# Feature-major residual add and output: transposed x2 kept in SBUF, expert sum added straight from PSUM, host-side output transpose

A Trainium2 kernel in raw Bass, reviewed for correctness before it was run.

## The reference

~~~python
import numpy as np
import jax
import jax.numpy as jnp
def _softmax(x, axis=-1):
    return jax.nn.softmax(x, axis=axis)
def _gelu(x):
    return jax.nn.gelu(x, approximate=True)
def _silu(x):
    return jax.nn.silu(x)
def _sigmoid(x):
    return jax.nn.sigmoid(x)
def _layernorm(x, axis=-1, eps=1e-05):
    m = jnp.mean(x, axis=axis, keepdims=True)
    v = jnp.var(x, axis=axis, keepdims=True)
    return (x - m) / jnp.sqrt(v + eps)
def _scatter_add(tgt, idx, src, axis=0):
    return tgt.at[idx].add(src)
def _segment_sum(src, seg, n):
    return jax.ops.segment_sum(src, seg, n)
kernel_name = 'mk_seq_preln_d1_jaxref_r8_404764'
def setup_inputs(seed: int=0):
    np.random.seed(seed)
    _w = jnp.asarray
    def _L0_attn_setup():
        import jax, jax.numpy as jnp
        import numpy as np
        NUM_HEADS = 8
        CHUNK = 64
        def _retention(q, k, v):
            B, Hn, L, DK = q.shape
            DV = v.shape[-1]
            C = CHUNK
            N = L // C
            dt = q.dtype
            gamma = (1.0 - jnp.exp2(-5.0 - jnp.arange(Hn, dtype=jnp.float32))).astype(dt)
            q = q * DK ** (-0.5)
            idx = jnp.arange(C)
            diff = idx[:, None] - idx[None, :]
            D = jnp.where(diff >= 0, gamma[:, None, None] ** diff, 0.0).astype(dt)
            decay_q = (gamma[:, None] ** (idx[None, :] + 1)).astype(dt)
            decay_k = (gamma[:, None] ** (C - 1 - idx[None, :])).astype(dt)
            decay_s = (gamma ** C).astype(dt)
            def to_chunks(x):
                return jnp.moveaxis(x.reshape(B, Hn, N, C, -1), 2, 0)
            qs, ks, vs = map(to_chunks, (q, k, v))
            def step(S, x):
                qc, kc, vc = x
                attn = jnp.einsum('bhid,bhjd->bhij', qc, kc) * D
                o_intra = jnp.einsum('bhij,bhje->bhie', attn, vc)
                o_inter = jnp.einsum('bhid,bhde->bhie', qc * decay_q[None, :, :, None], S)
                S_new = decay_s[None, :, None, None] * S + jnp.einsum('bhjd,bhje->bhde', kc * decay_k[None, :, :, None], vc)
                return (S_new, o_intra + o_inter)
            S0 = jnp.zeros((B, Hn, DK, DV), dt)
            _, o = jax.lax.scan(step, S0, (qs, ks, vs))
            return jnp.moveaxis(o, 0, 2).reshape(B, Hn, L, DV)
        def _xavier(key, fan_in, fan_out, gain=2 ** (-2.5)):
            limit = gain * np.sqrt(6.0 / (fan_in + fan_out))
            return jax.random.uniform(key, (fan_in, fan_out), jnp.float32, -limit, limit)
        key = jax.random.key(seed)
        k0, k1, k2, k3, k4 = jax.random.split(key, 5)
        B, L, D = (2, 512, 128)
        return {'hidden_states': jax.random.normal(k0, (B, L, D), jnp.float32), 'rel_pos': jnp.zeros((1,), jnp.float32), 'Wq': _xavier(k1, D, D), 'Wk': _xavier(k2, D, D), 'Wv': _xavier(k3, D, D), 'Wo': _xavier(k4, D, D)}
    _L0_attn_in = _L0_attn_setup()
    def _L0_ffn_setup():
        import jax, jax.numpy as jnp
        import numpy as np
        TOP_K = 2
        key = jax.random.key(seed)
        kx, kg, k1, k2 = jax.random.split(key, 4)
        B, T, D, E, H = (4, 128, 128, 8, 256)
        x = jax.random.normal(kx, (B, T, D), dtype=jnp.float32)
        Wg = jax.random.normal(kg, (D, E), dtype=jnp.float32) * 0.02
        W1 = jax.random.normal(k1, (E, D, H), dtype=jnp.float32) * 0.02
        W2 = jax.random.normal(k2, (E, H, D), dtype=jnp.float32) * 0.02
        return {'x': x, 'Wg': Wg, 'W1': W1, 'W2': W2}
    _L0_ffn_in = _L0_ffn_setup()
    _d = {'L0_attn_hidden_states': _L0_attn_in['hidden_states'], 'L0_attn_rel_pos': _L0_attn_in['rel_pos'], 'L0_attn_Wq': _L0_attn_in['Wq'], 'L0_attn_Wk': _L0_attn_in['Wk'], 'L0_attn_Wv': _L0_attn_in['Wv'], 'L0_attn_Wo': _L0_attn_in['Wo'], 'L0_ffn_Wg': _L0_ffn_in['Wg'], 'L0_ffn_W1': _L0_ffn_in['W1'], 'L0_ffn_W2': _L0_ffn_in['W2']}
    _x0 = _d['L0_attn_hidden_states']
    _d['L0_attn_hidden_states'] = jax.random.normal(jax.random.fold_in(jax.random.key(seed), 1), (2, 2048, 128), dtype=_x0.dtype)
    del _x0
    return _d
def reference(L0_attn_hidden_states, L0_attn_rel_pos, L0_attn_Wq, L0_attn_Wk, L0_attn_Wv, L0_attn_Wo, L0_ffn_Wg, L0_ffn_W1, L0_ffn_W2):
    def _L0_attn_ref(hidden_states, rel_pos, Wq, Wk, Wv, Wo):
        import jax, jax.numpy as jnp
        import numpy as np
        NUM_HEADS = 8
        CHUNK = 64
        def _retention(q, k, v):
            B, Hn, L, DK = q.shape
            DV = v.shape[-1]
            C = CHUNK
            N = L // C
            dt = q.dtype
            gamma = (1.0 - jnp.exp2(-5.0 - jnp.arange(Hn, dtype=jnp.float32))).astype(dt)
            q = q * DK ** (-0.5)
            idx = jnp.arange(C)
            diff = idx[:, None] - idx[None, :]
            D = jnp.where(diff >= 0, gamma[:, None, None] ** diff, 0.0).astype(dt)
            decay_q = (gamma[:, None] ** (idx[None, :] + 1)).astype(dt)
            decay_k = (gamma[:, None] ** (C - 1 - idx[None, :])).astype(dt)
            decay_s = (gamma ** C).astype(dt)
            def to_chunks(x):
                return jnp.moveaxis(x.reshape(B, Hn, N, C, -1), 2, 0)
            qs, ks, vs = map(to_chunks, (q, k, v))
            def step(S, x):
                qc, kc, vc = x
                attn = jnp.einsum('bhid,bhjd->bhij', qc, kc) * D
                o_intra = jnp.einsum('bhij,bhje->bhie', attn, vc)
                o_inter = jnp.einsum('bhid,bhde->bhie', qc * decay_q[None, :, :, None], S)
                S_new = decay_s[None, :, None, None] * S + jnp.einsum('bhjd,bhje->bhde', kc * decay_k[None, :, :, None], vc)
                return (S_new, o_intra + o_inter)
            S0 = jnp.zeros((B, Hn, DK, DV), dt)
            _, o = jax.lax.scan(step, S0, (qs, ks, vs))
            return jnp.moveaxis(o, 0, 2).reshape(B, Hn, L, DV)
        def _xavier(key, fan_in, fan_out, gain=2 ** (-2.5)):
            limit = gain * np.sqrt(6.0 / (fan_in + fan_out))
            return jax.random.uniform(key, (fan_in, fan_out), jnp.float32, -limit, limit)
        B, L, Dm = hidden_states.shape
        Hd = Dm // NUM_HEADS
        q = (hidden_states @ Wq).reshape(B, L, NUM_HEADS, Hd).transpose(0, 2, 1, 3)
        k = (hidden_states @ Wk).reshape(B, L, NUM_HEADS, Hd).transpose(0, 2, 1, 3)
        v = (hidden_states @ Wv).reshape(B, L, NUM_HEADS, Hd).transpose(0, 2, 1, 3)
        o = _retention(q, k, v)
        o = o.transpose(0, 2, 1, 3).reshape(B, L, Dm)
        return o @ Wo
    def _L0_ffn_ref(x, Wg, W1, W2):
        import jax, jax.numpy as jnp
        import numpy as np
        TOP_K = 2
        B, T, D = x.shape
        E = W1.shape[0]
        logits = jnp.einsum('btd,de->bte', x, Wg)
        probs = jax.nn.softmax(logits, axis=-1)
        top_w, top_i = jax.lax.top_k(probs, TOP_K)
        top_w = top_w / (jnp.sum(top_w, axis=-1, keepdims=True) + 1e-08)
        N = B * T
        oh = jax.nn.one_hot(top_i.reshape(N, TOP_K), E, dtype=x.dtype)
        combine = jnp.sum(oh * top_w.reshape(N, TOP_K)[..., None], axis=1)
        xt = x.reshape(N, D)
        h = jnp.einsum('td,edh->teh', xt, W1)
        h = jnp.square(jax.nn.relu(h))
        y = jnp.einsum('teh,ehd->ted', h, W2)
        out = jnp.einsum('te,ted->td', combine, y)
        return out.reshape(B, T, D)
    x = L0_attn_hidden_states
    x = x + _L0_attn_ref(_layernorm(x, axis=-1), L0_attn_rel_pos, L0_attn_Wq, L0_attn_Wk, L0_attn_Wv, L0_attn_Wo)
    x = x + _L0_ffn_ref(_layernorm(x, axis=-1), L0_ffn_Wg, L0_ffn_W1, L0_ffn_W2)
    return x
_drawn_inputs = setup_inputs
def setup_inputs(seed=0):
    import zlib
    import numpy as np
    out = dict(_drawn_inputs(seed))
    spreads = {}
    factors = {'L0_ffn_Wg': 4.553, 'L0_ffn_W1': 4.373, 'L0_ffn_W2': 4.04}
    for name, (base, spread) in spreads.items():
        noise = np.random.default_rng([zlib.crc32(name.encode()), seed]).standard_normal(out[name].shape)
        drawn = base * np.exp(spread * noise) if base else spread * noise
        out[name] = jnp.asarray(drawn.astype(out[name].dtype))
    for name, factor in factors.items():
        out[name] = (out[name] * factor).astype(out[name].dtype)
    return out
~~~

## The kernel before

This version passed the check below.

Parts that the change does not touch are left out, as marked.

~~~python
from contextlib import ExitStack
import concourse.bass as bass
from concourse import mybir
F32 = mybir.dt.float32
F32R = mybir.dt.float32r
U32 = mybir.dt.uint32
ALU = mybir.AluOpType
ACT = mybir.ActivationFunctionType
AX_X = mybir.AxisListType.X
P = 128
HEADS = 8
DH = P // HEADS
CHUNK = 64
PAIRS = HEADS // 2
PW = 2 * DH
TILE = 512
GROUPS = TILE // P
CHUNKS = TILE // CHUNK
TILES = 8
BATCHES = 2
PER_BATCH = TILES // BATCHES
EXPERTS = 8
TOP = 2
HIDDEN = 256
HALVES = HIDDEN // P
LN_EPS = 1e-5
TOP_EPS = 1e-8
PARTS = 4
PER_PART = EXPERTS // PARTS
DMA = 16
AHEAD = 1
X_RING = 6
XT_RING = 3
X2T_RING = 3
STAT_RING = 4
LAG = 3
SHARED_FROM = 6
C_CENTER = 0
C_FIRST = C_CENTER + P
C_EVEN = C_FIRST
C_ODD = C_EVEN + 1
C_IDENT = C_ODD + 1
C_DQ = C_IDENT + P
C_DK = C_DQ + CHUNK
C_DECAY = C_DK + P
C_SECOND = C_DECAY + HEADS * CHUNK
C_SMASK = C_SECOND
C_SDECAY = C_SMASK + PW
C_IOTA = C_SDECAY + PW * (CHUNKS + 1)
C_ALL = C_IOTA + EXPERTS
def place(s):
    return (s % BATCHES) * PER_BATCH + s // BATCHES
def buffers(s):
    return 1 if s == 1 else 0
def before(s):
    return 0 if s < 2 else 1 if s == 2 else s
def build(nc, x, x_tr, wq, wk, wv, wo, wg, w1, w2, constants, scratch, out):
    x_t = x.rearrange("b (t g p) d -> (b t) p g d", g=GROUPS, p=P)
    out_t = out.rearrange("b (t g p) d -> (b t) p g d", g=GROUPS, p=P)
    row = EXPERTS * TILE
    with ExitStack() as ctx:
        def sb(name, shape, dt=F32):
            return ctx.enter_context(nc.sbuf_tensor(name, shape, dt))
        def sem(name):
            return ctx.enter_context(nc.semaphore(name))
# ... lines 66 to 71 left out
        w2_hi, w2_lo = (sb(n, [P, EXPERTS * HALVES, P], F32R) for n in ("w2_hi", "w2_lo"))
        x_all = sb("x_all", [P, X_RING, GROUPS, P])
        x_t_in = sb("x_t_in", [P, XT_RING, TILE])
        minus_half = sb("minus_half", [P, GROUPS])
        half = sb("half", [P, GROUPS * TOP])
# ... lines 77 to 103 left out
        x_hi = sb("x_hi", [P, X2T_RING, TILE], F32R)
        x_lo = sb("x_lo", [P, X2T_RING, TILE], F32R)
        top = sb("top", [P, GROUPS])
        logit_sum = sb("logit_sum", [P, GROUPS, EXPERTS])
# ... lines 108 to 119 left out
        spread = sb("spread", [P, GROUPS, TOP, EXPERTS])
        combine_r = sb("combine_r", [P, EXPERTS, GROUPS])
        combine_t = sb("combine_t", [EXPERTS * GROUPS, P])
        late = scale[:, 1].rearrange("p e t -> p (e t)")
        w1_in = late[:, 0:EXPERTS * HIDDEN].rearrange("p (e h) -> p e h", h=HIDDEN)
        w2_in = late[:, EXPERTS * HIDDEN:2 * EXPERTS * HIDDEN].rearrange("p (n d) -> p n d", d=P)
        y_t = sb("y_t", [P, GROUPS, P])
        out_sb = sb("out_sb", [P, GROUPS, P])
        zeros = sb("zeros", [P, P])
        table_load = sb("table_load", [P, 1])
        h_ps = ctx.enter_context(nc.psum_tensor("h_ps", [P, 2, HALVES, TILE], F32))
        y_ps = ctx.enter_context(nc.psum_tensor("y_ps", [P, TILE], F32))
        bank = [ctx.enter_context(nc.psum_tensor(f"bank{i}", [P, TILE], F32)) for i in range(3)]
        b0 = (bank[0][:], h_ps[:, 0, 0])
        b1 = (bank[1][:], h_ps[:, 0, 1])
        b2 = (bank[2][:], h_ps[:, 1, 0])
        late_bank = bank[1][:]
        center_bank = (y_ps[:], h_ps[:, 1, 1])
        def v_bank(s):
            return b1[buffers(s)] if s < 2 else b2[0]
        def score_bank(s, pair):
            return (b0, b1, b2, b0)[pair][buffers(s)]
        def chunk_bank(s, c):
            return (b1, b2)[c][buffers(s)]
        def root_bank(s):
            return y_ps[:] if s == 0 else b0[0]
        def sum_bank(f):
            return b2[0] if f == TILES - 2 else y_ps[:]
        ident = cst[:, C_IDENT:C_IDENT + P]
        first_loaded, second_loaded = sem("first_loaded"), sem("second_loaded")
        center_loaded, w_center_done, w_center_ready = sem("center_loaded"), sem("w_center_done"), sem("w_center_ready")
        w1_loaded, w2_loaded, wg_loaded = sem("w1_loaded"), sem("w2_loaded"), sem("wg_loaded")
        piece_done, piece_whole, piece_low = sem("piece_done"), sem("piece_whole"), sem("piece_low")
        w2_high, w2_low = sem("w2_high"), sem("w2_low")
        zeroed, exponents_set, spare_zeroed = sem("zeroed"), sem("exponents_set"), sem("spare_zeroed")
        x_loaded = [sem(f"x_loaded{i}") for i in range(X_RING)]
        x_t_loaded = [sem(f"x_t_loaded{i}") for i in range(XT_RING)]
        norm_step = [sem(f"norm_step{i}") for i in range(2)]
        variance_ready = [sem(f"variance_ready{i}") for i in range(2)]
        rstd_ready = [sem(f"rstd_ready{i}") for i in range(2)]
        precision_ready = sem("precision_ready")
        q_done, k_done, v_done, kt_done = sem("q_done"), sem("k_done"), sem("v_done"), sem("kt_done")
        q_m_ready, q_d_ready, k_t_ready = sem("q_m_ready"), sem("q_d_ready"), sem("k_t_ready")
        k_d_ready, v_z_ready = sem("k_d_ready"), sem("v_z_ready")
        qk_done, attn_ready = sem("qk_done"), sem("attn_ready")
        u_done, update_ready, state_ready = sem("u_done"), sem("update_ready"), sem("state_ready")
        av_done, o_t_ready, wo_done, x2_ready = sem("av_done"), sem("o_t_ready"), sem("wo_done"), sem("x2_ready")
        t2_done, x_hi_ready, x_lo_ready = sem("t2_done"), sem("x_hi_ready"), sem("x_lo_ready")
        router_done, logit_sum_ready, top_ready, shifted_ready, logits_ready, expd_ready = (
            sem("router_done"), sem("logit_sum_ready"), sem("top_ready"), sem("shifted_ready"), sem("logits_ready"),
            sem("expd_ready"))
        choose_step, share_ready, root_ready, spread_ready = (
            sem("choose_step"), sem("share_ready"), sem("root_ready"), sem("spread_ready"))
        combine_ready, root_t_done, root_t_ready, root_stored = (
            sem("combine_ready"), sem("root_t_done"), sem("root_t_ready"), sem("root_stored"))
        scale_loaded = [[sem(f"scale_loaded{i}{j}") for j in range(PARTS)] for i in range(2)]
        h_done, act_s_ready, act_hi_ready, act_f_ready = (
            sem("h_done"), sem("act_s_ready"), sem("act_hi_ready"), sem("act_f_ready"))
        pool_low_ready, dve_low_ready = sem("pool_low_ready"), sem("dve_low_ready")
        y_done = sem("y_done")
        y_t_ready, yt_done, out_ready, out_stored = sem("y_t_ready"), sem("yt_done"), sem("out_ready"), sem("out_stored")
        NORM_STEPS = 2
        CHOOSE_STEPS = 9
        PIECES = 1 + EXPERTS // 2
        UNITS = TILES * EXPERTS
        def chunk_of(ap, c):
            return ap[..., CHUNK * c:CHUNK * (c + 1)]
        def by_expert(ap):
            return ap.unsqueeze(2).to_broadcast([P, GROUPS, EXPERTS])
        def dve_lows(u):
            return max(0, u + 1 - SHARED_FROM * EXPERTS)
        def pool_lows(u):
            return HALVES * (u + 1) - dve_lows(u)
        block = ctx.enter_context(nc.Block())
        @block.sync
        def _(sp):
            def load(s):
                if s >= X_RING:
                    sp.wait_ge(out_ready, s - X_RING + 1)
                sp.dma_start(x_all[:, s % X_RING], x_t[place(s)]).then_inc(x_loaded[s % X_RING], DMA)
            def load_transposed(s):
                if s >= XT_RING:
                    sp.wait_ge(v_done, s - XT_RING + 1)
                sp.dma_start(x_t_in[:, s % XT_RING], x_tr[place(s)]).then_inc(x_t_loaded[s % XT_RING], DMA)
            def scales(s):
                sp.wait_ge(root_t_ready, s + 1)
                if s >= 2:
                    for j in range(PARTS):
                        sp.wait_ge(scale_loaded[s % 2][j], DMA * (s // 2))
                sp.dma_start(scratch[s % 2].rearrange("(r p) -> r p", p=P), combine_t[:]).then_inc(root_stored, DMA)
                sp.wait_ge(root_stored, DMA * (s + 1))
                if s == 0:
                    sp.wait_ge(av_done, 2)
                elif s == 1:
                    sp.wait_ge(piece_low, PIECES)
                    sp.wait_ge(w2_low, 4)
                for j in range(PARTS):
                    if s >= 2:
                        sp.wait_ge(act_s_ready, EXPERTS * (s - 2) + PER_PART * (j + 1))
                    part = slice(j * row // PARTS, (j + 1) * row // PARTS)
                    sp.dma_start(scale[:, s % 2].rearrange("p e n -> p (e n)")[:, part],
                                 scratch[s % 2, part].partition_broadcast(P)).then_inc(scale_loaded[s % 2][j], DMA)
            def store(s):
                sp.wait_ge(out_ready, s + 1)
                sp.dma_start(out_t[place(s)], out_sb[:]).then_inc(out_stored, DMA)
            sp.dma_start(cst[:, C_CENTER:C_FIRST], constants[:, C_CENTER:C_FIRST]).then_inc(center_loaded, DMA)
            for n, w in enumerate((wq, wk, wv)):
                sp.dma_start(w_attn[:, n], w).then_inc(center_loaded, DMA)
            load_transposed(0)
            load(0)
            sp.dma_start(cst[:, C_FIRST:C_SECOND], constants[:, C_FIRST:C_SECOND]).then_inc(first_loaded, DMA)
            load_transposed(1)
            load(1)
            sp.dma_start(cst[:, C_SECOND:], constants[:, C_SECOND:]).then_inc(second_loaded, DMA)
            sp.dma_start(w_attn[:, 3], wo).then_inc(second_loaded, DMA)
            sp.dma_start(wg_in[:], wg).then_inc(wg_loaded, DMA)
            sp.dma_start(w1_in, w1.rearrange("e d h -> d e h")).then_inc(w1_loaded, DMA)
            sp.dma_start(w2_in, w2.rearrange("e (n h) d -> h (e n) d", h=P)).then_inc(w2_loaded, DMA)
            load_transposed(2)
            for s in range(2, AHEAD + 3):
                load(s)
            load_transposed(3)
# ... lines 242 to 251 left out
            store(TILES - 1)
            sp.wait_ge(out_stored, DMA * TILES)
        @block.tensor
        def _(pe):
# ... lines 256 to 258 left out
            def w1_product(f, e):
                u = EXPERTS * f + e
                if u == 0:
                    pe.wait_ge(piece_low, PIECES)
                    pe.wait_ge(x_hi_ready, 1)
                    pe.wait_ge(x_lo_ready, 1)
                    pe.wait_ge(o_t_ready, 2)
                elif u >= 2:
                    if e == 0:
                        pe.wait_ge(x_hi_ready, f + 1)
                        pe.wait_ge(x_lo_ready, f + 1)
                    pe.wait_ge(act_s_ready, u - 1)
                for n in range(HALVES):
                    cols = slice(n * P, (n + 1) * P)
                    h = h_ps[:, u % 2, n]
                    pe.matmul(h, w1_lo[:, e, cols], x_hi[:, f % X2T_RING], start=True, stop=False)
                    pe.matmul(h, w1_hi[:, e, cols], x_lo[:, f % X2T_RING], start=False, stop=False)
                    last = pe.matmul(h, w1_hi[:, e, cols], x_hi[:, f % X2T_RING], start=False, stop=True)
                last.then_inc(h_done, 1)
            def w2_product(u):
                f, e, r = u // EXPERTS, u % EXPERTS, u % 4
                if u == 0:
                    pe.wait_ge(w2_high, 1)
                    pe.wait_ge(w2_low, 4)
                    pe.wait_ge(root_t_ready, 1)
                elif e == 0 and f < TILES - 2:
                    pe.wait_ge(y_t_ready, f)
                elif e == 0:
                    pe.wait_ge(y_t_ready, f - 1)
                    pe.wait_ge(o_t_ready, TILES)
                y = sum_bank(f)
                pe.wait_ge(act_hi_ready, u + 1)
                for n in range(HALVES):
                    pe.matmul(y, w2_lo[:, HALVES * e + n], act_hi[:, r, n], start=(e == 0 and n == 0), stop=False)
                    pe.matmul(y, w2_hi[:, HALVES * e + n], act_hi[:, r, n], start=False, stop=False)
                pe.wait_ge(pool_low_ready, pool_lows(u))
                if dve_lows(u):
                    pe.wait_ge(dve_low_ready, dve_lows(u))
                for n in range(HALVES):
                    last = pe.matmul(y, w2_hi[:, HALVES * e + n], act_lo[:, r, n], start=False,
                                     stop=(e == EXPERTS - 1 and n == HALVES - 1))
                last.then_inc(y_done, 1)
            def center_attention():
                pe.wait_ge(center_loaded, 4 * DMA)
                pe.matmul(b1[0][:, 0:3 * P], cst[:, C_CENTER:C_CENTER + P], w_attn[:, 0:3].rearrange("p n d -> p (n d)"),
                          start=True, stop=True).then_inc(w_center_done, 1)
            def center_piece(i):
                if i == 0:
                    pe.wait_ge(wg_loaded, DMA)
                elif i == 1:
                    pe.wait_ge(w1_loaded, DMA)
                if i >= 2:
                    pe.wait_ge(piece_whole, i - 1)
                whole = wg_in[:] if i == 0 else w1_in[:, 2 * i - 2:2 * i].rearrange("p e h -> p (e h)")
                pe.matmul(center_bank[i % 2][:, 0:whole.shape[1]], cst[:, C_CENTER:C_CENTER + P], whole,
                          start=True, stop=True).then_inc(piece_done, 1)
            def project_qk(s):
                b = buffers(s)
                if s == 0:
                    pe.wait_ge(w_center_ready, 1)
                pe.wait_ge(x_t_loaded[s % XT_RING], DMA * (s // XT_RING + 1))
                if before(s):
                    pe.wait_ge(o_t_ready, before(s))
                if s == 3:
                    pe.wait_ge(root_t_ready, 2)
                elif s >= 4:
                    pe.wait_ge(out_ready, s - 3)
                pe.matmul(b2[b], w_center[:, 0], x_t_in[:, s % XT_RING], start=True, stop=True).then_inc(q_done, 1)
                pe.matmul(b0[b], w_center[:, 1], x_t_in[:, s % XT_RING], start=True, stop=True).then_inc(k_done, 1)
            def project_v(s):
                b = buffers(s)
                if s >= 2:
                    pe.wait_ge(q_d_ready, s + 1)
# ... lines 332 to 335 left out
            def transpose_k(s):
# ... lines 337 to 340 left out
                for g in range(GROUPS):
                    last = pe.transpose(b0[b][:, P * g:P * (g + 1)], k_t[b][:, P * g:P * (g + 1)], ident)
                last.then_inc(kt_done, 1)
            def scores(s, pairs):
# ... lines 345 to 399 left out
            def project_out(s):
                if s == 0:
                    pe.wait_ge(second_loaded, 2 * DMA)
                elif s == 1:
                    pe.wait_ge(logit_sum_ready, 1)
                pe.wait_ge(o_t_ready, s + 1)
                for g in range(GROUPS):
                    last = pe.matmul(late_bank[:, P * g:P * (g + 1)], o_t[buffers(s)][:, g], w_attn[:, 3], start=True, stop=True)
                last.then_inc(wo_done, 1)
            def transpose_x2(s):
                pe.wait_ge(x2_ready, s + 1)
                for g in range(GROUPS):
                    last = pe.transpose(late_bank[:, P * g:P * (g + 1)], x_all[:, s % X_RING, g], ident)
                last.then_inc(t2_done, 1)
            def route(s):
                r = s % X2T_RING
                pe.wait_ge(x_hi_ready, s + 1)
                pe.wait_ge(x_lo_ready, s + 1)
                if s == 0:
                    pe.wait_ge(piece_low, 1)
                parts = wg_parts[:].rearrange("p n e -> p (n e)")
                for g in range(GROUPS):
                    o = late_bank[:, 2 * EXPERTS * g:2 * EXPERTS * (g + 1)]
                    pe.matmul(o, x_lo[:, r, P * g:P * (g + 1)], parts, start=True, stop=False)
                    last = pe.matmul(o, x_hi[:, r, P * g:P * (g + 1)], parts, start=False, stop=True)
                last.then_inc(router_done, 1)
            def transpose_roots(s):
                pe.wait_ge(combine_ready, s + 1)
                if s == 0:
                    pe.wait_ge(piece_whole, PIECES)
                elif s < TILES - 1:
                    pe.wait_ge(attn_ready, PAIRS * (s + 2))
                else:
                    pe.wait_ge(out_ready, s - 2)
                pe.transpose(root_bank(s)[0:EXPERTS * GROUPS, 0:P], combine_r[:].rearrange("p e g -> p (e g)"),
                             ident).then_inc(root_t_done, 1)
            def transpose_y(f):
                pe.wait_ge(y_t_ready, f + 1)
                if f + AHEAD + 1 < TILES:
                    pe.wait_ge(root_t_ready, f + AHEAD + 2)
                else:
                    pe.wait_ge(out_ready, f)
                for g in range(GROUPS):
                    last = pe.transpose(b0[0][:, P * g:P * (g + 1)], y_t[:, g], ident)
                last.then_inc(yt_done, 1)
            def slot(f, n):
                a, p = f + AHEAD + 1, f + AHEAD
                if p < TILES:
                    if n == 0:
                        project_out(p)
                    if n == 2:
                        transpose_x2(p)
                    if n == (5 if a < TILES else 4):
                        route(p)
                    if n == (12 if a < TILES else 13):
                        transpose_roots(p)
                if a < TILES:
# ... lines 457 to 466 left out
                    if n == 11:
                        state_updates(a)
                    if n == 13:
                        outputs_within(a)
                    if n == 14:
                        outputs_before(a)
                if f >= 1 and n == 14:
                    transpose_y(f - 1)
            pe.wait_ge(zeroed, 1)
            keep_warm(8)
            center_attention()
            project_qk(0)
            project_v(0)
            transpose_k(0)
# ... lines 481 to 517 left out
                    if EXPERTS * f + e >= LAG:
                        w2_product(EXPERTS * f + e - LAG)
                    if f >= 1 or e >= 4:
                        slot(f, 2 * e + 1)
            for u in range(UNITS - LAG, UNITS):
                w2_product(u)
            transpose_y(TILES - 1)
        @block.vector
        def _(dve):
            def statistics(s, which):
                r, xs = s % STAT_RING, x_all[:, s % X_RING]
                if which == 0:
                    dve.wait_ge(x_loaded[s % X_RING], DMA * (s // X_RING + 1))
                for g in range(GROUPS):
                    last = nc.vector.bn_stats(stats[:, which, r, g], xs[:, g])
                last.then_inc(norm_step[which], 1)
                dve.wait_ge(norm_step[which], NORM_STEPS * s + 1)
                for g in range(GROUPS):
                    last = nc.vector.bn_aggr(moments[:, which, r, g], stats[:, which, r, g])
                last.then_inc(norm_step[which], 1)
                dve.wait_ge(norm_step[which], NORM_STEPS * s + 2)
                if s >= STAT_RING:
                    dve.wait_ge(rstd_ready[which], s - STAT_RING + 1)
                nc.vector.tensor_scalar(variance[:, which, r], moments[:, which, r, :, 1], LN_EPS, None, ALU.add
                                        ).then_inc(variance_ready[which], 1)
                if which == 0:
# ... lines 544 to 606 left out
            def low_x(s):
                r = s % X2T_RING
                dve.wait_ge(x_hi_ready, s + 1)
                nc.vector.tensor_tensor(x_lo[:, r], late_bank, x_hi[:, r].bitcast(F32), ALU.subtract
                                        ).then_inc(x_lo_ready, 1)
            def shift_logits(s):
                dve.wait_ge(router_done, s + 1)
                l_ps = late_bank[:, 0:2 * GROUPS * EXPERTS].rearrange("p (g n e) -> p g e n", n=2, e=EXPERTS)
                nc.vector.tensor_reduce(logit_sum[:], l_ps, AX_X, ALU.add).then_inc(logit_sum_ready, 1)
                dve.wait_ge(logit_sum_ready, s + 1)
                nc.vector.tensor_reduce(top[:], logit_sum[:], AX_X, ALU.max).then_inc(top_ready, 1)
# ... lines 618 to 625 left out
            def choose(s):
# ... lines 627 to 631 left out
                last.then_inc(choose_step, 1)
                nc.vector.tensor_reduce(total[:], expd[:], AX_X, ALU.add).then_inc(choose_step, 1)
                chosen_step(1)
                for g in range(GROUPS):
# ... lines 636 to 638 left out
                nc.vector.scalar_tensor_tensor(out=denom[:, 0], in0=total[:], scalar=TOP_EPS, in1=best[:, :, 0],
                                               op0=ALU.mult, op1=ALU.add).then_inc(choose_step, 1)
                chosen_step(3)
                nc.vector.tensor_copy(best_f[:], best_at[:, :, 0:TOP]).then_inc(choose_step, 1)
                chosen_step(4)
                nc.vector.tensor_tensor(denom[:, 1], denom[:, 0], best[:, :, 1], ALU.add).then_inc(choose_step, 1)
                iota = cst[:, C_IOTA:C_IOTA + EXPERTS].unsqueeze(1).to_broadcast([P, GROUPS * TOP, EXPERTS])
                chosen_step(5)
# ... lines 647 to 658 left out
            def spread_roots(s):
# ... lines 660 to 668 left out
                nc.vector.tensor_tensor(combine_r[:].rearrange("p e g -> p g e"), spread[:, :, 0], spread[:, :, 1],
                                        ALU.add).then_inc(combine_ready, 1)
            def scale_h(f, e):
                u = EXPERTS * f + e
# ... lines 673 to 679 left out
                nc.vector.scalar_tensor_tensor(
                    out=act_s[:, u % 2], in0=h_ps[:, u % 2], scalar=0.0,
                    in1=scale[:, f % 2, e].unsqueeze(1).to_broadcast([P, HALVES, TILE]),
                    op0=ALU.max, op1=ALU.mult).then_inc(act_s_ready, 1)
            def low(u):
                if u < SHARED_FROM * EXPERTS:
                    return
                dve.wait_ge(act_f_ready, u + 1)
                dve.wait_ge(y_done, u - 3)
                nc.vector.tensor_tensor(act_lo[:, u % 4, 1], act_f[:, u % 2, 1], act_hi[:, u % 4, 1].bitcast(F32),
                                        ALU.subtract).then_inc(dve_low_ready, 1)
            def add_experts(f):
                dve.wait_ge(yt_done, f + 1)
                if f >= 1:
                    dve.wait_ge(out_stored, DMA * f)
                nc.vector.tensor_tensor(out_sb[:], b0[0].rearrange("p (g d) -> p g d", d=P), x_all[:, f % X_RING],
                                        ALU.add).then_inc(out_ready, 1)
            nc.vector.memset(zeros[:], 0.0).then_inc(zeroed, 1)
            nc.vector.memset(v_flat[0], 0.0).then_inc(zeroed, 1)
            nc.vector.memset(update[:], 0.0).then_inc(zeroed, 1)
            dve.wait_ge(zeroed, 3)
            statistics(0, 0)
            dve.wait_ge(first_loaded, DMA)
# ... lines 703 to 730 left out
            for f in range(TILES):
                a, p, u = f + AHEAD + 1, f + AHEAD, EXPERTS * f
                scale_h(f, 0)
                low(u - 1)
                if f >= 1 and p < TILES:
                    add_attention(p)
                scale_h(f, 1)
                low(u)
                if f >= 1 and a < TILES:
                    decay_q(a)
                if f >= 1 and p < TILES:
                    low_x(p)
                    statistics(p, 1)
                scale_h(f, 2)
                low(u + 1)
                if f >= 1 and a < TILES:
                    decay_k(a)
                if p < TILES <= a:
                    shift_logits(p)
                scale_h(f, 3)
                low(u + 2)
                if f >= 1 and a < TILES:
                    shift_logits(p)
                    decay_scores(a, (0, 1))
# ... lines 755 to 769 left out
                scale_h(f, 6)
                low(u + 5)
                if a + 1 < TILES:
                    statistics(a + 1, 0)
                scale_h(f, 7)
                low(u + 6)
                if f >= 1:
                    add_experts(f - 1)
            low(UNITS - 1)
            add_experts(TILES - 1)
        @block.scalar
        def _(act):
            def copy_centered():
                act.wait_ge(w_center_done, 1)
                nc.scalar.copy(w_center[:].rearrange("p n d -> p (n d)"), b1[0][:, 0:3 * P]).then_inc(w_center_ready, 1)
            def high_piece(i):
                act.wait_ge(piece_done, i + 1)
                hi, whole = ((wg_parts[:, 0], wg_in[:]) if i == 0 else
                             (w[:, 2 * i - 2:2 * i].rearrange("p e h -> p (e h)") for w in (w1_hi, w1_in)))
                nc.scalar.copy(hi, center_bank[i % 2][:, 0:hi.shape[1]])
                nc.scalar.copy(whole, center_bank[i % 2][:, 0:hi.shape[1]]).then_inc(piece_whole, 1)
            def high_second():
                act.wait_ge(w2_loaded, DMA)
                nc.scalar.copy(w2_hi[:], w2_in).then_inc(w2_high, 1)
            def mask_q(s):
                b = buffers(s)
# ... lines 796 to 800 left out
            def copy_k(s):
                act.wait_ge(k_done, s + 1)
                nc.scalar.copy(k_t[buffers(s)], b0[buffers(s)]).then_inc(k_t_ready, 1)
            def copy_v(s):
                b = buffers(s)
# ... lines 806 to 816 left out
            def copy_o(s):
# ... lines 818 to 821 left out
                for c in range(2):
                    last = nc.scalar.copy(o_t[b][:, :, c],
                                          chunk_bank(s, c)[:, 0:TILE // 2].rearrange("p (g i) -> p g i", i=CHUNK))
                last.then_inc(o_t_ready, 1)
            def high_x(s):
                act.wait_ge(t2_done, s + 1)
                if s >= X2T_RING:
                    act.wait_ge(h_done, EXPERTS * (s - X2T_RING + 1))
                nc.scalar.copy(x_hi[:, s % X2T_RING], late_bank).then_inc(x_hi_ready, 1)
            def exponentiate(s):
                act.wait_ge(logits_ready, s + 1)
                if s >= 1:
                    act.wait_ge(choose_step, CHOOSE_STEPS * s)
                nc.scalar.activation(expd[:], logits[:], ACT.Exp).then_inc(expd_ready, 1)
            def copy_roots(s):
                act.wait_ge(root_t_done, s + 1)
                if s >= 1:
                    act.wait_ge(root_stored, DMA * s)
                nc.scalar.copy(combine_t[:], root_bank(s)[0:EXPERTS * GROUPS, 0:P]).then_inc(root_t_ready, 1)
            def square_high(u):
                act.wait_ge(act_s_ready, u + 1)
                if u >= 4:
                    act.wait_ge(y_done, u - 3)
                nc.scalar.activation(act_hi[:, u % 4], act_s[:, u % 2], ACT.Square).then_inc(act_hi_ready, 1)
            def square_whole(u):
                if u >= 2:
                    act.wait_ge(pool_low_ready, pool_lows(u - 2))
                    if dve_lows(u - 2):
                        act.wait_ge(dve_low_ready, dve_lows(u - 2))
                nc.scalar.activation(act_f[:, u % 2], act_s[:, u % 2], ACT.Square).then_inc(act_f_ready, 1)
            def square(u):
                square_high(u)
                square_whole(u)
            def copy_y(f):
                act.wait_ge(y_done, EXPERTS * (f + 1))
                if f >= 1:
                    act.wait_ge(yt_done, f)
                nc.scalar.copy(y_t[:].rearrange("p g n -> p (g n)"), sum_bank(f)).then_inc(y_t_ready, 1)
            act.wait_ge(zeroed, 1)
            nc.scalar.activation(table_load[:], zeros[:, 0:1], ACT.Exp)
            act.wait_ge(zeroed, 3)
            copy_centered()
            act.wait_ge(first_loaded, DMA)
            mask_q(0)
# ... lines 866 to 869 left out
            copy_v(1)
            high_piece(0)
            high_piece(1)
            copy_o(0)
            high_piece(2)
            high_x(0)
            high_piece(3)
            high_piece(4)
            exponentiate(0)
            mask_q(2)
            copy_k(2)
            copy_o(1)
            copy_roots(0)
            high_second()
            high_x(1)
            copy_v(2)
            exponentiate(1)
            for f in range(TILES):
                a, p, u = f + AHEAD + 1, f + AHEAD, EXPERTS * f
                if f >= 1 and a < TILES:
                    mask_q(a)
                square(u)
                if f >= 1 and a < TILES:
                    copy_k(a)
                if f >= 1 and p < TILES:
                    high_x(p)
                square(u + 1)
                if f >= 1 and a < TILES:
                    copy_v(a)
                square_high(u + 2)
                if f >= 1:
                    copy_y(f - 1)
                square_whole(u + 2)
                if p < TILES <= a:
                    exponentiate(p)
                square(u + 3)
                if f >= 1 and a < TILES:
                    exponentiate(p)
                square(u + 4)
                square(u + 5)
                if p < TILES:
                    copy_roots(p)
                square(u + 6)
                if a < TILES:
                    copy_o(a)
                square(u + 7)
            copy_y(TILES - 1)
        @block.gpsimd
        def _(pool):
            def root_variance(s, which):
                r = s % STAT_RING
                pool.wait_ge(variance_ready[which], s + 1)
                if s >= STAT_RING:
# ... lines 923 to 931 left out
            def low_piece(i):
                pool.wait_ge(piece_whole, i + 1)
                hi, lo, whole = ((wg_parts[:, 0], wg_parts[:, 1], wg_in[:]) if i == 0 else
                                 (w[:, 2 * i - 2:2 * i].rearrange("p e h -> p (e h)") for w in (w1_hi, w1_lo, w1_in)))
                nc.gpsimd.tensor_tensor(lo, whole, hi.bitcast(F32), ALU.subtract).then_inc(piece_low, 1)
# ... lines 937 to 942 left out
            def low(u):
                pool.wait_ge(act_f_ready, u + 1)
                if u >= 4:
                    pool.wait_ge(y_done, u - 3)
                for n in range(HALVES if u < SHARED_FROM * EXPERTS else 1):
                    nc.gpsimd.tensor_tensor(act_lo[:, u % 4, n], act_f[:, u % 2, n], act_hi[:, u % 4, n].bitcast(F32),
# ... lines 949 to 985 left out
def constant_table():
# ... lines 987 to 994 left out
    t[:, C_DECAY:C_DECAY + HEADS * CHUNK] = np.tile(decay.transpose(1, 0, 2).reshape(CHUNK, -1), (2, 1))
    head = np.arange(P) // DH
    t[:, C_DQ:C_DQ + CHUNK] = gamma[head][:, None] ** (i[None, :] + 1) * DH ** -0.5
    t[:, C_DK:C_DK + P] = np.tile(gamma[head][None, :] ** (CHUNK - 1 - i[:, None]), (2, 1))
    t[:, C_EVEN] = head % 2 == 0
    t[:, C_ODD] = head % 2 == 1
    t[:, C_SMASK:C_SMASK + PW] = (head % 2)[:, None] == (np.arange(PW) // DH)[None, :]
    step = np.where(np.arange(CHUNKS + 1) > 0, gamma[head][:, None] ** CHUNK, 0.0)
    t[:, C_SDECAY:C_SDECAY + PW * (CHUNKS + 1)] = np.tile(step, (1, PW))
    t[:, C_IOTA:C_IOTA + EXPERTS] = np.arange(EXPERTS)
    return t.astype(np.float32)
def kernel(**inputs):
    import numpy as np
    import concourse.bacc as bacc
    from concourse.bass_utils import run_bass_kernel_spmd
    nc = bacc.Bacc("TRN2", target_bir_lowering=False, num_devices=1)
    names = {"x": "L0_attn_hidden_states", "wq": "L0_attn_Wq", "wk": "L0_attn_Wk", "wv": "L0_attn_Wv",
             "wo": "L0_attn_Wo", "wg": "L0_ffn_Wg", "w1": "L0_ffn_W1", "w2": "L0_ffn_W2"}
    arrays = {k: np.ascontiguousarray(inputs[n]) for k, n in names.items()}
    arrays["x_tr"] = np.ascontiguousarray(arrays["x"].reshape(TILES, TILE, P).transpose(0, 2, 1))
    arrays["constants"] = constant_table()
    args = {k: nc.dram_tensor(k, a.shape, F32, kind="ExternalInput").ap() for k, a in arrays.items()}
    scratch = nc.dram_tensor("scratch", (2, EXPERTS * TILE), F32, kind="Internal").ap()
    out = nc.dram_tensor("out", arrays["x"].shape, F32, kind="ExternalOutput").ap()
    build(nc, scratch=scratch, out=out, **args)
    result = run_bass_kernel_spmd(nc, [arrays], core_ids=[0])
    return result.results[0]["out"]
~~~

## The change

The change removes the per-tile transpose of the expert sum back to token order. ScalarE keeps a copy of the transposed residual that is already in `late_bank`, and VectorE adds it directly to the accumulated expert output in PSUM. The result is stored feature-major and the host transposes it back. This saves four PE transposes per tile, frees `b0` earlier, and lets `x_all` slots be reloaded sooner.

~~~diff
--- before.py
+++ after.py
@@ -55,9 +55,8 @@
 def before(s):
     return 0 if s < 2 else 1 if s == 2 else s
 def build(nc, x, x_tr, wq, wk, wv, wo, wg, w1, w2, constants, scratch, out):
     x_t = x.rearrange("b (t g p) d -> (b t) p g d", g=GROUPS, p=P)
-    out_t = out.rearrange("b (t g p) d -> (b t) p g d", g=GROUPS, p=P)
     row = EXPERTS * TILE
     with ExitStack() as ctx:
         def sb(name, shape, dt=F32):
             return ctx.enter_context(nc.sbuf_tensor(name, shape, dt))
@@ -122,10 +121,10 @@
         combine_t = sb("combine_t", [EXPERTS * GROUPS, P])
         late = scale[:, 1].rearrange("p e t -> p (e t)")
         w1_in = late[:, 0:EXPERTS * HIDDEN].rearrange("p (e h) -> p e h", h=HIDDEN)
         w2_in = late[:, EXPERTS * HIDDEN:2 * EXPERTS * HIDDEN].rearrange("p (n d) -> p n d", d=P)
-        y_t = sb("y_t", [P, GROUPS, P])
-        out_sb = sb("out_sb", [P, GROUPS, P])
+        x2_t = sb("x2_t", [P, X2T_RING, TILE])
+        out_sb = sb("out_sb", [P, TILE])
         zeros = sb("zeros", [P, P])
         table_load = sb("table_load", [P, 1])
         h_ps = ctx.enter_context(nc.psum_tensor("h_ps", [P, 2, HALVES, TILE], F32))
         y_ps = ctx.enter_context(nc.psum_tensor("y_ps", [P, TILE], F32))
@@ -164,8 +163,9 @@
         qk_done, attn_ready = sem("qk_done"), sem("attn_ready")
         u_done, update_ready, state_ready = sem("u_done"), sem("update_ready"), sem("state_ready")
         av_done, o_t_ready, wo_done, x2_ready = sem("av_done"), sem("o_t_ready"), sem("wo_done"), sem("x2_ready")
         t2_done, x_hi_ready, x_lo_ready = sem("t2_done"), sem("x_hi_ready"), sem("x_lo_ready")
+        x2_t_ready = sem("x2_t_ready")
         router_done, logit_sum_ready, top_ready, shifted_ready, logits_ready, expd_ready = (
             sem("router_done"), sem("logit_sum_ready"), sem("top_ready"), sem("shifted_ready"), sem("logits_ready"),
             sem("expd_ready"))
         choose_step, share_ready, root_ready, spread_ready = (
@@ -176,9 +176,9 @@
         h_done, act_s_ready, act_hi_ready, act_f_ready = (
             sem("h_done"), sem("act_s_ready"), sem("act_hi_ready"), sem("act_f_ready"))
         pool_low_ready, dve_low_ready = sem("pool_low_ready"), sem("dve_low_ready")
         y_done = sem("y_done")
-        y_t_ready, yt_done, out_ready, out_stored = sem("y_t_ready"), sem("yt_done"), sem("out_ready"), sem("out_stored")
+        out_ready, out_stored = sem("out_ready"), sem("out_stored")
         NORM_STEPS = 2
         CHOOSE_STEPS = 9
         PIECES = 1 + EXPERTS // 2
         UNITS = TILES * EXPERTS
@@ -194,9 +194,10 @@
         @block.sync
         def _(sp):
             def load(s):
                 if s >= X_RING:
-                    sp.wait_ge(out_ready, s - X_RING + 1)
+                    sp.wait_ge(t2_done, s - X_RING + 1)
+                    sp.wait_ge(norm_step[1], NORM_STEPS * (s - X_RING) + 1)
                 sp.dma_start(x_all[:, s % X_RING], x_t[place(s)]).then_inc(x_loaded[s % X_RING], DMA)
             def load_transposed(s):
                 if s >= XT_RING:
                     sp.wait_ge(v_done, s - XT_RING + 1)
@@ -220,9 +221,9 @@
                     sp.dma_start(scale[:, s % 2].rearrange("p e n -> p (e n)")[:, part],
                                  scratch[s % 2, part].partition_broadcast(P)).then_inc(scale_loaded[s % 2][j], DMA)
             def store(s):
                 sp.wait_ge(out_ready, s + 1)
-                sp.dma_start(out_t[place(s)], out_sb[:]).then_inc(out_stored, DMA)
+                sp.dma_start(out[place(s)], out_sb[:]).then_inc(out_stored, DMA)
             sp.dma_start(cst[:, C_CENTER:C_FIRST], constants[:, C_CENTER:C_FIRST]).then_inc(center_loaded, DMA)
             for n, w in enumerate((wq, wk, wv)):
                 sp.dma_start(w_attn[:, n], w).then_inc(center_loaded, DMA)
             load_transposed(0)
@@ -281,11 +282,11 @@
                     pe.wait_ge(w2_high, 1)
                     pe.wait_ge(w2_low, 4)
                     pe.wait_ge(root_t_ready, 1)
                 elif e == 0 and f < TILES - 2:
-                    pe.wait_ge(y_t_ready, f)
+                    pe.wait_ge(out_ready, f)
                 elif e == 0:
-                    pe.wait_ge(y_t_ready, f - 1)
+                    pe.wait_ge(out_ready, f - 1)
                     pe.wait_ge(o_t_ready, TILES)
                 y = sum_bank(f)
                 pe.wait_ge(act_hi_ready, u + 1)
                 for n in range(HALVES):
@@ -318,12 +319,10 @@
                     pe.wait_ge(w_center_ready, 1)
                 pe.wait_ge(x_t_loaded[s % XT_RING], DMA * (s // XT_RING + 1))
                 if before(s):
                     pe.wait_ge(o_t_ready, before(s))
-                if s == 3:
-                    pe.wait_ge(root_t_ready, 2)
-                elif s >= 4:
-                    pe.wait_ge(out_ready, s - 3)
+                if s >= 3:
+                    pe.wait_ge(root_t_ready, s - 1)
                 pe.matmul(b2[b], w_center[:, 0], x_t_in[:, s % XT_RING], start=True, stop=True).then_inc(q_done, 1)
                 pe.matmul(b0[b], w_center[:, 1], x_t_in[:, s % XT_RING], start=True, stop=True).then_inc(k_done, 1)
             def project_v(s):
                 b = buffers(s)
@@ -414,8 +413,9 @@
             def route(s):
                 r = s % X2T_RING
                 pe.wait_ge(x_hi_ready, s + 1)
                 pe.wait_ge(x_lo_ready, s + 1)
+                pe.wait_ge(x2_t_ready, s + 1)
                 if s == 0:
                     pe.wait_ge(piece_low, 1)
                 parts = wg_parts[:].rearrange("p n e -> p (n e)")
                 for g in range(GROUPS):
@@ -429,20 +429,11 @@
                     pe.wait_ge(piece_whole, PIECES)
                 elif s < TILES - 1:
                     pe.wait_ge(attn_ready, PAIRS * (s + 2))
                 else:
-                    pe.wait_ge(out_ready, s - 2)
+                    pe.wait_ge(root_t_ready, s)
                 pe.transpose(root_bank(s)[0:EXPERTS * GROUPS, 0:P], combine_r[:].rearrange("p e g -> p (e g)"),
                              ident).then_inc(root_t_done, 1)
-            def transpose_y(f):
-                pe.wait_ge(y_t_ready, f + 1)
-                if f + AHEAD + 1 < TILES:
-                    pe.wait_ge(root_t_ready, f + AHEAD + 2)
-                else:
-                    pe.wait_ge(out_ready, f)
-                for g in range(GROUPS):
-                    last = pe.transpose(b0[0][:, P * g:P * (g + 1)], y_t[:, g], ident)
-                last.then_inc(yt_done, 1)
             def slot(f, n):
                 a, p = f + AHEAD + 1, f + AHEAD
                 if p < TILES:
                     if n == 0:
@@ -469,10 +460,8 @@
                     if n == 13:
                         outputs_within(a)
                     if n == 14:
                         outputs_before(a)
-                if f >= 1 and n == 14:
-                    transpose_y(f - 1)
             pe.wait_ge(zeroed, 1)
             keep_warm(8)
             center_attention()
             project_qk(0)
@@ -520,9 +509,8 @@
                     if f >= 1 or e >= 4:
                         slot(f, 2 * e + 1)
             for u in range(UNITS - LAG, UNITS):
                 w2_product(u)
-            transpose_y(TILES - 1)
         @block.vector
         def _(dve):
             def statistics(s, which):
                 r, xs = s % STAT_RING, x_all[:, s % X_RING]
@@ -688,13 +676,13 @@
                 dve.wait_ge(y_done, u - 3)
                 nc.vector.tensor_tensor(act_lo[:, u % 4, 1], act_f[:, u % 2, 1], act_hi[:, u % 4, 1].bitcast(F32),
                                         ALU.subtract).then_inc(dve_low_ready, 1)
             def add_experts(f):
-                dve.wait_ge(yt_done, f + 1)
+                dve.wait_ge(y_done, EXPERTS * (f + 1))
+                dve.wait_ge(x2_t_ready, f + 1)
                 if f >= 1:
                     dve.wait_ge(out_stored, DMA * f)
-                nc.vector.tensor_tensor(out_sb[:], b0[0].rearrange("p (g d) -> p g d", d=P), x_all[:, f % X_RING],
-                                        ALU.add).then_inc(out_ready, 1)
+                nc.vector.tensor_tensor(out_sb[:], sum_bank(f), x2_t[:, f % X2T_RING], ALU.add).then_inc(out_ready, 1)
             nc.vector.memset(zeros[:], 0.0).then_inc(zeroed, 1)
             nc.vector.memset(v_flat[0], 0.0).then_inc(zeroed, 1)
             nc.vector.memset(update[:], 0.0).then_inc(zeroed, 1)
             dve.wait_ge(zeroed, 3)
@@ -744,8 +732,10 @@
                 scale_h(f, 2)
                 low(u + 1)
                 if f >= 1 and a < TILES:
                     decay_k(a)
+                if f >= 1:
+                    add_experts(f - 1)
                 if p < TILES <= a:
                     shift_logits(p)
                 scale_h(f, 3)
                 low(u + 2)
@@ -772,10 +762,8 @@
                 if a + 1 < TILES:
                     statistics(a + 1, 0)
                 scale_h(f, 7)
                 low(u + 6)
-                if f >= 1:
-                    add_experts(f - 1)
             low(UNITS - 1)
             add_experts(TILES - 1)
         @block.scalar
         def _(act):
@@ -827,8 +815,13 @@
                 act.wait_ge(t2_done, s + 1)
                 if s >= X2T_RING:
                     act.wait_ge(h_done, EXPERTS * (s - X2T_RING + 1))
                 nc.scalar.copy(x_hi[:, s % X2T_RING], late_bank).then_inc(x_hi_ready, 1)
+            def keep_x(s):
+                act.wait_ge(x_lo_ready, s + 1)
+                if s >= X2T_RING:
+                    act.wait_ge(out_ready, s - X2T_RING + 1)
+                nc.scalar.copy(x2_t[:, s % X2T_RING], late_bank).then_inc(x2_t_ready, 1)
             def exponentiate(s):
                 act.wait_ge(logits_ready, s + 1)
                 if s >= 1:
                     act.wait_ge(choose_step, CHOOSE_STEPS * s)
@@ -851,13 +844,8 @@
                 nc.scalar.activation(act_f[:, u % 2], act_s[:, u % 2], ACT.Square).then_inc(act_f_ready, 1)
             def square(u):
                 square_high(u)
                 square_whole(u)
-            def copy_y(f):
-                act.wait_ge(y_done, EXPERTS * (f + 1))
-                if f >= 1:
-                    act.wait_ge(yt_done, f)
-                nc.scalar.copy(y_t[:].rearrange("p g n -> p (g n)"), sum_bank(f)).then_inc(y_t_ready, 1)
             act.wait_ge(zeroed, 1)
             nc.scalar.activation(table_load[:], zeros[:, 0:1], ACT.Exp)
             act.wait_ge(zeroed, 3)
             copy_centered()
@@ -872,8 +860,9 @@
             high_piece(1)
             copy_o(0)
             high_piece(2)
             high_x(0)
+            keep_x(0)
             high_piece(3)
             high_piece(4)
             exponentiate(0)
             mask_q(2)
@@ -882,8 +871,9 @@
             copy_roots(0)
             high_second()
             high_x(1)
             copy_v(2)
+            keep_x(1)
             exponentiate(1)
             for f in range(TILES):
                 a, p, u = f + AHEAD + 1, f + AHEAD, EXPERTS * f
                 if f >= 1 and a < TILES:
@@ -893,14 +883,13 @@
                     copy_k(a)
                 if f >= 1 and p < TILES:
                     high_x(p)
                 square(u + 1)
+                if f >= 1 and p < TILES:
+                    keep_x(p)
                 if f >= 1 and a < TILES:
                     copy_v(a)
-                square_high(u + 2)
-                if f >= 1:
-                    copy_y(f - 1)
-                square_whole(u + 2)
+                square(u + 2)
                 if p < TILES <= a:
                     exponentiate(p)
                 square(u + 3)
                 if f >= 1 and a < TILES:
@@ -912,9 +901,8 @@
                 square(u + 6)
                 if a < TILES:
                     copy_o(a)
                 square(u + 7)
-            copy_y(TILES - 1)
         @block.gpsimd
         def _(pool):
             def root_variance(s, which):
                 r = s % STAT_RING
@@ -1014,8 +1002,8 @@
     arrays["x_tr"] = np.ascontiguousarray(arrays["x"].reshape(TILES, TILE, P).transpose(0, 2, 1))
     arrays["constants"] = constant_table()
     args = {k: nc.dram_tensor(k, a.shape, F32, kind="ExternalInput").ap() for k, a in arrays.items()}
     scratch = nc.dram_tensor("scratch", (2, EXPERTS * TILE), F32, kind="Internal").ap()
-    out = nc.dram_tensor("out", arrays["x"].shape, F32, kind="ExternalOutput").ap()
+    out = nc.dram_tensor("out", (TILES, P, TILE), F32, kind="ExternalOutput").ap()
     build(nc, scratch=scratch, out=out, **args)
     result = run_bass_kernel_spmd(nc, [arrays], core_ids=[0])
-    return result.results[0]["out"]
+    return np.ascontiguousarray(result.results[0]["out"].transpose(0, 2, 1)).reshape(arrays["x"].shape)
~~~

## The check

The check is the build for the chip, then a run in the instruction-level simulator with its race detector on. The run must end, and the outputs must be finite and agree with the reference within bounds. The ways it can end:

A. it passes
B. a data race: two accesses to the same memory (SBUF, PSUM or DRAM) that nothing orders, a PSUM bank conflict among them
C. a semaphore race: a wait that different increments can meet, or an increment or clear that is not ordered with a wait and can change what the wait sees
D. deadlock or hang: instructions wait on each other for ever, whether the build finds the cycle, the simulator stops, or the run times out
E. NaN or inf turns up in an output or on the way
F. wrong values: finite, but they differ from the reference by more than the check allows
G. a read of memory that was never written or still holds another tile's data, or an access out of bounds
H. the build refuses the kernel: no space, an operand or instruction that the hardware rules do not allow, or a check of the builder such as low-precision accumulation
I. the chip stops the program with an error

## The review, before the run

**`late_bank` (bank 1).** PE writes it in `transpose_x2`. ACT reads it in `high_x`, DVE in `low_x`, and now ACT again in `keep_x`. `act.wait_ge(x_lo_ready, s + 1)` keeps the second ACT read clear of the DVE read, so there is no same-bank conflict (the Trainium skill's PSUM page makes even two reads collide). `route` overwrites the bank only after `pe.wait_ge(x2_t_ready, s + 1)`. Safe.

**`x2_t`, three slots.** `keep_x(s)` overwrites the slot of tile s-3 after `out_ready >= s - 2`, which is exactly `add_experts(s-3)`. In loop trip f, p = f+1 and the wait is for `add_experts(f-2)`, placed in DVE trip f-1. Safe, with no cycle.

**Sum banks.** The last unit of tile f-1 runs on PE at (f, 2), because LAG is 3. `add_experts(f-1)` waits `y_done >= 8f`. `w2_product(8f)` at (f, 3) waits `out_ready >= f`.
- Tile 6 uses `b2[0]`, guarded by `o_t_ready >= 8`.
- Tile 7 returns to `y_ps` and waits `out_ready >= 6`, which is `add_experts(5)`, the last `y_ps` reader. Correct.

**Cycle check on the new PE–DVE edge.** Before `add_experts(f-1)`, DVE needs `scale_h(f,2)`, `low(8f+1)` and `decay_k(f+2)`.
- Of PE's work, `scale_h(f,2)` waits directly only for `w1_product(f,2)`.
- For shared units, `low(8f-1)` comes right after `scale_h(f,0)`, so `y_done` can reach 8f.
- `decay_k` needs `transpose_k(f+2)` on PE before (f, 3). That slot number is not shown. `route` sits at n = 5 with attention and at 4 without it, which suggests `transpose_k` is at or below 4.

**`out_sb`.** `add_experts(f)` waits `out_stored >= 16f`, and now runs at position 2 of trip f+1 instead of its end. `store(f-1)` must therefore not sit behind `scales(f+2)` in the SP queue. The SP loop is hidden, but the `store(TILES - 1)` after it fits `scales(f+1)` then `store(f-1)`, which works.

**`x_all`.** The remaining visible readers are both `statistics` calls, `add_attention` and `transpose_x2`. `load(s)` waits `t2_done >= s-5` and `norm_step[1] >= 2(s-6)+1`, the increment on the last `bn_stats` of tile s-6. The in-place add is ordered through `x2_ready` before `t2_done`. Safe.

**`b0`.** With `transpose_y` gone, its last use before `project_qk(s)` is the root transpose of tile s-2. `root_t_ready >= s-1` covers `copy_roots(s-2)`. Earlier score reads are covered by `o_t_ready >= s`. `transpose_roots(7)` waits `root_t_ready >= 7`; `copy_roots(6)` already followed all tile-7 `attn_ready`. Safe.

**Prologue.** `keep_x(0)` blocks `high_piece(3)` and `high_piece(4)`. `center_piece(4)` needs only `piece_whole >= 3`, met by `high_piece(2)`. `exponentiate(0)` already forced `low_x(0)` ahead of later ACT work.

`keep_x(1)` follows `copy_v(2)`, so `route(1)` now depends on `project_v(2)`. PE must issue `project_v(2)` first. The steady slots and the old ACT order (`high_x(1)`, `copy_v(2)`, `exponentiate(1)`) suggest it does. This deserves the least trust, because the PE prologue is hidden.

**Layout and numerics.** Column g·128+p in `late_bank`, `h_ps`, `scale` and `y_ps` is the same token. The host `transpose(0, 2, 1)` inverts the packing used for `x_tr`, with the same `place(s)`. The residual takes one fp32 transpose instead of the expert sum taking one. The add has one PSUM input and one SBUF input.

**Space.** `x2_t` costs 6 KiB per partition and `y_t` returns 2. The visible tensors total about 161 KiB, and the hidden attention buffers perhaps 30. The skill's SBUF page gives about 208 KiB usable.

**Uninitialised data.** `x2_t` and `out_sb` are written whole before they are read.

Chances: A 82%, B 4%, C 1%, D 8%, E 0.5%, F 1.5%, G 0.5%, H 2%, I 0.5%.

Forecast: A.

## The result

The version passed the check. It also gave the right result on a Trainium2 chip.

## An earlier try

An earlier version of this change failed with a data race:

~~~text
PsumBankConflict: PSUM bank conflict (core 0): DVE READ(bank1) and the earlier Activation READ(bank1) both use PSUM bank 6, partitions 0-31, and nothing orders them: the earlier instruction is Activation instruction #26 and engine DVE is only synchronized with Activation instructions through #25. Two engines may not access one 2048-byte PSUM bank within the same 32-partition quadrant at the same time, reads included and whether or not their bytes overlap (here partitions 0-127 on Activation and 0-127 on DVE): the bank is one single-ported RAM per partition and the hardware does not arbitrate. On trn2 the NEFF runs to completion and NRT reports TRAINIUM_NC_ERROR_TYPE_PSUM_COLLISION (NRT_EXEC_COMPLETED_WITH_ERR, code 1004), a colliding read can return corrupted data and a colliding Activation or DVE write is mostly dropped; measured for every pairing of a PE write, an Activation read or write and a DVE read or write in one block, clean across quadrants and across banks. Order the two with a semaphore wait, or put them on different banks. (neuron-cc's scheduler fences such pairs, in a pass concourse does not run; Tile serializes the accesses to each PSUM bank.)
[cut]
~~~

From that version to this one:

~~~diff
--- before.py
+++ after.py
@@ -810,18 +810,20 @@
                 for c in range(2):
                     last = nc.scalar.copy(o_t[b][:, :, c],
                                           chunk_bank(s, c)[:, 0:TILE // 2].rearrange("p (g i) -> p g i", i=CHUNK))
                 last.then_inc(o_t_ready, 1)
             def high_x(s):
                 act.wait_ge(t2_done, s + 1)
                 if s >= X2T_RING:
                     act.wait_ge(h_done, EXPERTS * (s - X2T_RING + 1))
                 nc.scalar.copy(x_hi[:, s % X2T_RING], late_bank).then_inc(x_hi_ready, 1)
+            def keep_x(s):
+                act.wait_ge(x_lo_ready, s + 1)
                 if s >= X2T_RING:
                     act.wait_ge(out_ready, s - X2T_RING + 1)
                 nc.scalar.copy(x2_t[:, s % X2T_RING], late_bank).then_inc(x2_t_ready, 1)
             def exponentiate(s):
                 act.wait_ge(logits_ready, s + 1)
                 if s >= 1:
                     act.wait_ge(choose_step, CHOOSE_STEPS * s)
                 nc.scalar.activation(expd[:], logits[:], ACT.Exp).then_inc(expd_ready, 1)
             def copy_roots(s):
@@ -853,39 +855,43 @@
             copy_v(0)
             mask_q(1)
             copy_k(1)
             copy_v(1)
             high_piece(0)
             high_piece(1)
             copy_o(0)
             high_piece(2)
             high_x(0)
+            keep_x(0)
             high_piece(3)
             high_piece(4)
             exponentiate(0)
             mask_q(2)
             copy_k(2)
             copy_o(1)
             copy_roots(0)
             high_second()
             high_x(1)
             copy_v(2)
+            keep_x(1)
             exponentiate(1)
             for f in range(TILES):
                 a, p, u = f + AHEAD + 1, f + AHEAD, EXPERTS * f
                 if f >= 1 and a < TILES:
                     mask_q(a)
                 square(u)
                 if f >= 1 and a < TILES:
                     copy_k(a)
                 if f >= 1 and p < TILES:
                     high_x(p)
                 square(u + 1)
+                if f >= 1 and p < TILES:
+                    keep_x(p)
                 if f >= 1 and a < TILES:
                     copy_v(a)
                 square(u + 2)
                 if p < TILES <= a:
                     exponentiate(p)
                 square(u + 3)
                 if f >= 1 and a < TILES:
                     exponentiate(p)
                 square(u + 4)
~~~

## Why

**The transposed residual in `late_bank`.** This is where the earlier try failed, so it decides. `late_bank` is `bank[1]`. With four banks for `h_ps` and one each for `y_ps` and `bank[0]`, that is PSUM bank 6, the bank in the message.

The earlier try made the `x2_t` copy inside `high_x`, right behind the copy that raises `x_hi_ready`. `low_x` waits only for `x_hi_ready`, so DVE could read the bank while ACT was still reading it for `x2_t`. The message fits: DVE was ordered after Activation #25 but not after #26. Those two numbers are not counted out here.

The new `keep_x` starts with `act.wait_ge(x_lo_ready, s + 1)`, which `low_x` raises when its read completes. The three reads now run in the order `high_x`, `low_x`, `keep_x`.

The other side of the bank is the PE write in `route`. It waits for `pe.wait_ge(x2_t_ready, s + 1)`. Without that line `x_lo_ready` would release `route` at the same moment as `keep_x`, and a PE write could meet the ACT read (not run). The earlier try already had this line, because the diff between the two tries touches only ACT.

**The sum bank.** `add_experts(f)` reads it after `y_done >= 8(f + 1)`. For tiles 1 to 5, `w2_product(8f)` reopens it after `out_ready >= f`. Tile 6 goes to `b2[0]` behind `o_t_ready >= 8`. Tile 7 goes back to `y_ps` and waits for `out_ready >= 6`, which includes `add_experts(5)`, the last reader of `y_ps` before tile 7.

The wait can be met. With LAG 3, `w2_product(8f - 1)` falls at e = 2 of trip f and `w2_product(8f)` at e = 3. On DVE, `add_experts(f - 1)` stands before `scale_h(f, 3)`. `w1_product(f, 3)` needs `act_s_ready >= 8f + 2`, which `scale_h(f, 1)` supplies. Left at its old place after `scale_h(f, 7)`, the add would have been waited for by PE too early. PE would stand at `w2_product(8f)`, before the later `w1_product` calls that those `scale_h` calls need: a deadlock (not run).

**`x2_t`, three slots.** In trip f + 1, `keep_x(f + 2)` reuses the slot of tile f - 1. It waits for `out_ready >= f`, raised by `add_experts(f - 1)` in DVE trip f.

**`b0`.** The removed `transpose_y` carried an order by the way: in the old code, `transpose_y(s - 4)` waited for `root_t_ready >= s - 1`. The new `project_qk` states it directly with `pe.wait_ge(root_t_ready, s - 1)`. ACT issues `copy_roots(s - 2)` before `copy_o(s - 1)`, so the `o_t_ready >= s` wait may already cover it. No run shows which of the two is needed.

**`x_all`.** The final add no longer reads it, so `load(s)` waits for the last visible reader on each engine: `t2_done` for the PE transpose and `norm_step[1] >= 2(s - 6) + 1` for the second `bn_stats`. Each covers a different engine.

**Numbers.** The expert sum and `x2_t` both hold features on partitions and tokens on columns, so the add is element by element. The host's `transpose(0, 2, 1)` with the same `place(s)` restores token order. The add has one PSUM input and one SBUF input. Taking the residual straight from PSUM would break the PSUM page's limit of one PSUM tensor input per VectorE instruction, beyond which the second input reads as zeros.

**Not settled by the text shown.** The SP loop, the PE prologue and the slot of `transpose_k` are left out, so the absence of a cycle there rests on the passing run.

## On a chip

This version also gave the right result on a Trainium2 chip, but how many runs that was is not shown. The Trainium skill's page "PSUM — Partial Sum Buffer" says colliding reads can return wrong data, near the edge of the overlap even without an error, so one right run is weaker evidence on bank ordering than the race detector's pass. The earlier try's behaviour on a chip is not shown.

## The review in hindsight

The forecast was right. The step that decided it came first: "`act.wait_ge(x_lo_ready, s + 1)` keeps the second ACT read clear of the DVE read". The earlier try failed at exactly that pair of reads when the line was missing, and the review also treated two reads as a conflict. It then closed the PE side with the `x2_t_ready` wait in `route`.

The PE–DVE edge was followed in code order, down to which `scale_h` and `low` calls come before the moved `add_experts`, and the tile 6 and 7 bank switch was checked with numbers.

One step rests partly on inference. "The visible tensors total about 161 KiB" needs shapes read off from uses, since many declarations are left out; adding up the tensors whose uses are shown that way gives about 160 KiB. The "perhaps 30" for the hidden attention buffers is an estimate. What the declarations themselves show is the net growth: 6 KiB for `x2_t` against 2 KiB saved from `y_t`. The place named as least trusted, the PE prologue, could not be closed from the text, and the review said so.

## What to carry to other kernels

When a PSUM bank gains another reader, list every engine that touches the same 32-partition quadrant of the bank between the PE write and the next PE write, and require an order, such as a wait, between each pair on different engines, reads against reads included. A semaphore raised by an engine's first read of a bank does not cover a second read that the same engine issues just after it. The next PE writer must then wait for the last reader in the chain.
